# A change to a kernel

A Trainium2 kernel in raw Bass. Each change is traced through the code before it is run; then its result is given, and at the end why.

## The inputs

The reference program's inputs, by name, type and shape:

~~~text
L0_attn_x: float32 [8, 512, 128]
L0_attn_Wq: float32 [128, 128]
L0_attn_bq: float32 [128]
L0_attn_Wdown: float32 [128, 32]
L0_attn_bdown: float32 [32]
L0_attn_Wup: float32 [32, 256]
L0_attn_bup: float32 [256]
L0_attn_Wout: float32 [128, 128]
L0_attn_bout: float32 [128]
L0_ffn_ln1_weight: float32 [128]
L0_ffn_ln1_bias: float32 [128]
L0_ffn_ln2_weight: float32 [128]
L0_ffn_ln2_bias: float32 [128]
L0_ffn_qkv_weight: float32 [192, 128]
L0_ffn_proj_weight: float32 [128, 128]
L0_ffn_router_weight: float32 [128, 8]
L0_ffn_moe_w1: float32 [8, 128, 256]
L0_ffn_moe_w2: float32 [8, 256, 128]
~~~

## The kernel

This version passes the check below. Parts that the changes do not touch are left out, as marked.

~~~python
from contextlib import ExitStack
import numpy as np
import concourse.bass as bass
from concourse import mybir
F32 = mybir.dt.float32
BF16 = mybir.dt.bfloat16
U32 = mybir.dt.uint32
ALU = mybir.AluOpType
ACT = mybir.ActivationFunctionType
AX_X = mybir.AxisListType.X
P = 128
S, T, D = 8, 512, 128
TT = T // P
NT = S * TT
H, HD = 16, 8
LAT = 32
G, QH = 4, 4
GW = (QH + 2) * HD
QKV = G * GW
E, FF, TOPK = 8, 256, 2
FH = FF // P
CAP = int(np.ceil(S * T * TOPK / E * 1.25))
CT = CAP // P
SLOTS = E * CAP
EPS = 1e-5
SCALE = float(1.0 / np.sqrt(np.float32(HD)))
NEG = -3.0e38
CHUNK = S // 2
LOOP = range(3, 7)
HELPED_QK = [2, 1, 0] + [2] * len(LOOP) + [0]
HELPED_PV = range(2, 6)
SUMMED_QK, QK_TILES = (0, 1, 2, 7), 2
BUSY, FEW_TILES = range(2, 6), 2
BANKS = 4
def build(nc, x, wq, bq, wdown, bdown, wupk, wupv, wout, bout, ln1w, ln1b, ln2w, ln2b,
          wqkv, wproj, wrouter, w1, w2, cos, sin, identf, ones1, tri, allones, rev8, ebase, dump, out):
    slots_d = nc.dram_tensor("slot_rows", (SLOTS + S * T * TOPK, D), F32, kind="Internal").ap()
    expert_d = nc.dram_tensor("expert_rows", (SLOTS, D), F32, kind="Internal").ap()
    with ExitStack() as ctx:
        def sb(name, shape, dt=F32):
            return ctx.enter_context(nc.sbuf_tensor(name, shape, dt))
        def ps(name, shape, dt=F32):
            return ctx.enter_context(nc.psum_tensor(name, shape, dt))
        def sem(name):
            return ctx.enter_context(nc.semaphore(name))
        def room(of, at, *shape):
            n = int(np.prod(shape))
            names = [f"a{k}" for k in range(len(shape))]
            return of[:, at:at + n].rearrange(f"p ({' '.join(names)}) -> p {' '.join(names)}", **dict(zip(names, shape)))
        given = dict(identf=identf, ln1w=ln1w, ln1b=ln1b, wqkv=wqkv, wdown=wdown, bdown=bdown, wq=wq, bq=bq, ones1=ones1,
                     wupk=wupk, wupv=wupv, cos=cos, sin=sin, wproj=wproj, ln2w=ln2w, ln2b=ln2b, wrouter=wrouter,
# ... lines 52 to 56 left out
        C = {n: sb("c_" + n, sizes[n], BF16 if n in ("tri", "allones") else F32) for n in given}
# ... lines 58 to 100 left out
        UNIT = S * (S + 1) // 2 * QH * HD
        def from_key(kind, par, t):
            first = (t * S - t * (t - 1) // 2) * QH * HD
            return room(prod, (2 * kind + par) * 2 * UNIT, 2, UNIT)[:, :, first:first + (S - t) * QH * HD]
        sc = score[:, 0, 0:2 * S * S * QH].rearrange("p (l t s q) -> p l t s q", l=2, t=S, s=S)
        sc2 = score[:, 0, 2 * S * S * QH:].rearrange("p (l t s q) -> p l t s q", l=2, t=S, s=S)
# ... lines 107 to 121 left out
        names = """consts_in filled
# ... lines 123 to 126 left out
            route diff_done route_exp mask_done pos_ready index_done zero_done zero_out scattered
            prod_done sum_done help_qk help_pv score_done row_max row_diff row_exp row_sum row_inv score_sum value_prod value_part value_sum ao_done ao_ready aoT_done
            attn_ready attn_done
            part_ready part_kept
            tail_in gate_in f_step silu_done gate_done res_done""".split()
        W = {n: sem(n) for n in names}
# ... lines 133 to 135 left out
        def ev(half, par):
            return 2 * half + par
        def after(half, par):
            return (half, 1) if par == 0 else (half + 1, 0)
        def wait_past(eng, name, count):
            if not isinstance(count, int) or count > 0:
                eng.wait_ge(W[name] if isinstance(name, str) else name, count)
        def staggered(eng, first, second):
            first(0, 0, False)
            first(0, 1, False)
            second(0, 0, False)
            first(1, 0, True)
            second(0, 1, False)
            with eng.Fori(1, S // 2 - 1) as half:
                for par in range(2):
                    first(*after(half, par), True)
                    second(half, par, True)
            first(S // 2 - 1, 1, True)
            second(S // 2 - 1, 0, True)
            second(S // 2 - 1, 1, True)
        def in_pairs(eng, body, last=S):
            body(0, 0, False)
            body(0, 1, False)
            with eng.Fori(1, last // 2) as half:
                for par in range(2):
                    body(half, par, True)
        n_consts = 16 * len(given)
        chunks = [(i, min(T, CAP - i)) for i in range(0, CAP, T)]
        PARTS = 3 + 3 * FH + 3
        def fourth(eng, first, expert, attention):
            def with_experts(half, par):
                first(half + 2, par)
                expert(half, 0)
                expert(half, 1)
                attention(half + 2, par)
            for s in (0, 1):
                first(s, s)
                attention(s, s)
            with_experts(0, 0)
            with eng.Fori(0, E // 4 - 1) as j:
                with_experts(2 * j + 1, 1)
                with_experts(2 * j + 2, 0)
            with_experts(E // 2 - 1, 1)
            for s in (S - 2, S - 1):
                first(s, s % 2)
                attention(s, s % 2)
        def few(s):
            return TT if isinstance(s, int) and s not in BUSY else FEW_TILES
        def counted(s, of_batch):
            if isinstance(s, int):
                return sum(of_batch(i) for i in range(s))
            each = of_batch(LOOP.start)
            return each * s + (counted(LOOP.start, of_batch) - each * LOOP.start)
        helped_qk = lambda i: HELPED_QK[i]
        own_qk = lambda i: TT - HELPED_QK[i]
        vector_sums = lambda i: TT - 1 - (QK_TILES if i in SUMMED_QK else 0)
        def help_before(s, helped):
            return min(max(s - helped.start, 0), len(helped)) if isinstance(s, int) else s - helped.start
        def value_products(eng, half, par, lg):
            at = (2 * par + lg) * GW + (QH + 1) * HD
            for t in range(S):
                i = eng.tensor_tensor(from_key(1, par, t)[:, lg].rearrange("p (s q d) -> p s q d", q=QH, d=HD), sc2[:, lg, t, t:S, :].unsqueeze(3).broadcast_to([P, S - t, QH, HD]),
                                      qkv_t[:, t, half, at:at + HD].unsqueeze(1).unsqueeze(1).broadcast_to([P, S - t, QH, HD]), ALU.mult)
            return i
        def qk_product(eng, dst, s, sp, a):
            at = slice(a * D, (a + 1) * D)
            return eng.tensor_tensor(dst.rearrange("p (h g d) -> p h g d", h=H, g=H),
                                     q_all[:, s, at].rearrange("p (h d) -> p h d", d=HD).unsqueeze(2).broadcast_to([P, H, H, HD]),
                                     k_all[:, s, at].rearrange("p (g d) -> p g d", d=HD).unsqueeze(1).broadcast_to([P, H, H, HD]), ALU.mult)
        def qk_product_wide(eng, dst, s, sp, a):
            at = slice(a * D, (a + 1) * D)
            return eng.tensor_tensor(dst.rearrange("p (d h g) -> p d h g", h=H, g=H),
                                     q_all[:, s, at].rearrange("p (h d) -> p d h", d=HD).unsqueeze(3).broadcast_to([P, HD, H, H]),
                                     k_all[:, s, at].rearrange("p (g d) -> p d g", d=HD).unsqueeze(2).broadcast_to([P, HD, H, H]), ALU.mult)
        def pv_product(eng, s, sp, a):
            return eng.tensor_tensor(value_buf[a].rearrange("p (g h d) -> p g h d", g=H, h=H),
                                     score[:, sp, a * H * H:(a + 1) * H * H].rearrange("p (h g) -> p g h", g=H).unsqueeze(3)
                                     .broadcast_to([P, H, H, HD]),
                                     v_all[:, s, a * D:(a + 1) * D].rearrange("p (d g) -> p g d", g=H).unsqueeze(2)
                                     .broadcast_to([P, H, H, HD]), ALU.mult)
        @block.sync
        def _(sp):
            for s in range(S):
                sp.dma_start(xn_all[:, s], x[s].rearrange("(a p) d -> p a d", p=P)).then_inc(x_in[s // CHUNK], 16)
            for n, src in given.items():
                sp.dma_start(C[n][:], src).then_inc(W["consts_in"], 16)
            sp.wait_ge(W["zero_done"], 1)
            for k in range(CT):
                sp.dma_start(slots_d[k * E * P:(k + 1) * E * P, :].rearrange("(p a) d -> p a d", p=P),
                             zeros[:].broadcast_to([P, E, D])).then_inc(W["zero_out"], 16)
            def load(half, par):
                e = ev(half, par)
                sp.dma_start(w1_sb[:, par], w1[e]).then_inc(w_in[par], 16)
                sp.dma_start(w2_sb[:, par], w2[e].rearrange("(f p) d -> p f d", p=P)).then_inc(w_in[par], 16)
                sp.dma_start(xe[:, par], slots_d[bass.ds(e * CAP, CAP), :].rearrange("(a p) d -> p a d", p=P)).then_inc(xe_in[par], 16)
            def store(half, par):
                e = ev(half, par)
                sp.wait_ge(W["part_kept"], PARTS * (e + 1))
                sp.dma_start(expert_d[bass.ds(e * CAP, CAP), :].rearrange("(a p) d -> p a d", p=P), ye[:, par]).then_inc(ye_out[par], 16)
            sp.wait_ge(W["index_done"], 1)
            sp.wait_ge(W["z2_kept"], S)
            sp.wait_ge(W["scattered"], 16 * NT * TOPK)
            load(0, 0)
            load(0, 1)
            with sp.Fori(0, E // 2 - 1) as half:
                for par in range(2):
                    store(half, par)
                    load(half + 1, par)
            store(E // 2 - 1, 0)
            store(E // 2 - 1, 1)
            sp.wait_ge(W["score_done"], S)
            sp.wait_ge(W["score_sum"], QK_TILES * len(SUMMED_QK))
            sp.dma_start(xr, x.rearrange("s (a p) d -> p (s a) d", p=P).rearrange("p (s a) d -> p s a d", a=TT)).then_inc(W["tail_in"], 16)
            with sp.Fori(0, S // 2) as half:
                for par in range(2):
                    s = ev(half, par)
                    sp.wait_ge(W["res_done"], s + 1)
                    sp.dma_start(out[s].rearrange("(a p) d -> p a d", p=P), xr[:, s]).then_inc(y_out[par], 16)
            for par in range(2):
                sp.wait_ge(y_out[par], 16 * (S // 2))
        @block.vector
        def _(dve):
            V = nc.vector
# ... lines 259 to 263 left out
            def link(name, ins):
                ins.then_inc(W[name], 1)
                count[name] += 1
                dve.wait_ge(W[name], count[name])
            def statistics(first, last):
                with dve.Fori(first, last) as s:
                    for a in range(TT):
                        i = V.bn_stats(stat[:, s * TT + a, :], xn_all[:, s, a, :])
                    i.then_inc(W["moments"], 1)
                count["moments"] += last - first
                dve.wait_ge(W["moments"], count["moments"])
            def deviations(first, last, row, devs):
                J = slice(first * TT, last * TT)
# ... lines 277 to 336 left out
            def rotate_q(s, first):
                q = q_all[:, s, :]
                dve.wait_ge(W["q_done"], s + 1)
                if not first:
                    dve.wait_ge(W["rope_q"], s)
                V.tensor_tensor(t1[:, 0], q, C["cos"][:], ALU.mult)
                V.tensor_tensor(halves(t2[:, 0])[:, :, 0, :], halves(q)[:, :, 1, :], halves(C["sin"][:])[:, :, 0, :], ALU.mult)
                V.tensor_tensor(halves(t2[:, 0])[:, :, 1, :], halves(q)[:, :, 0, :], halves(C["sin"][:])[:, :, 1, :],
                                ALU.mult).then_inc(W["q_read"], 1)
                dve.wait_ge(W["q_read"], s + 1)
                V.tensor_tensor(q, t1[:, 0], t2[:, 0], ALU.add).then_inc(W["rope_q"], 1)
            in_pairs(dve, unit)
            rotate_q(S - 1, False)
            def rotated(half, par):
                s = ev(half, par)
                dve.wait_ge(W["rope_k"], s + 1)
                V.tensor_tensor(k_all[:, s, :], turned_k[par][0], turned_k[par][1], ALU.add).then_inc(W["roped_k"], 1)
            def residual(half, par, steady):
                s = ev(half, par)
                dve.wait_ge(W["proj_ready"], s + 1)
                V.tensor_tensor(xn_all[:, s], bank[2 + par][:].rearrange("p (a d) -> p a d", a=TT), xn_all[:, s], ALU.add).then_inc(W["h1_done"], 1)
                dve.wait_ge(W["h1_done"], s + 1)
                for a in range(TT):
                    i = V.bn_stats(stat[:, s * TT + a, :], xn_all[:, s, a, :])
                i.then_inc(W["moments"], 1)
                rotated(half, par)
# ... lines 363 to 374 left out
            def scores(s, sp):
# ... lines 376 to 382 left out
                def product(a):
                    (qk_product_wide if a < summed else qk_product)(V, prodA[:, buf[a], :], s, sp, a).then_inc(W["prod_done"], 1)
                def total(a):
                    nonlocal sums
                    if a < own:
                        dve.wait_ge(W["prod_done"], counted(s, own_qk) + order.index(a) + 1)
                        src = prodA[:, buf[a], :]
                    else:
                        dve.wait_ge(W["help_qk"], counted(s, helped_qk) + a - own + 1)
                        src = help_buf[kind][a]
                    i = V.tensor_reduce(score[:, sp, a * H * H:(a + 1) * H * H], src.rearrange("p (m d) -> p m d", d=HD), AX_X, ALU.add)
                    i.then_inc(W["score_done" if a == TT - 1 else "sum_done"], 1)
                    sums = sums + 1
                if kind > 0:
                    dve.wait_ge(W["sum_done"], sums)
                    dve.wait_ge(W["score_done"], s)
                    if kind - 1 in SUMMED_QK:
                        dve.wait_ge(W["score_sum"], QK_TILES * len([i for i in SUMMED_QK if i < kind]))
                product(0)
                if summed and own > 2:
                    product(2)
                    total(2)
                    dve.wait_ge(W["sum_done"], sums)
                    product(1)
                    if own > 3:
                        dve.wait_ge(W["score_sum"], QK_TILES * SUMMED_QK.index(kind) + 1)
                        product(3)
                    total(3)
                else:
                    product(1)
                    for a in range(summed, TT):
# ... lines 414 to 420 left out
            def step(ins):
                link("route", ins)
            lg = logit[:]
            full = lambda v: v[:].unsqueeze(2).broadcast_to([P, NT, E])
            each = lambda v: v[:].unsqueeze(1).broadcast_to([P, NT, E])
            dve.wait_ge(W["logit_kept"], 1)
            for k in range(TOPK):
# ... lines 428 to 435 left out
            dve.wait_ge(W["route_exp"], 1)
            step(V.tensor_scalar(tmp1[:], gate[:, 1, :], 1.0, None, ALU.add))
            step(V.reciprocal(gate[:, 0, :], tmp1[:]))
            step(V.tensor_tensor(gate[:, 1, :], gate[:, 1, :], gate[:, 0, :], ALU.mult))
# ... lines 440 to 451 left out
            place, fits = cum[:, src], cum[:, 1 - src]
            step(V.tensor_scalar(fits, place, float(CAP), None, ALU.is_lt))
            step(V.tensor_tensor(place, place, each(C["ebase"]), ALU.add))
            for k in range(TOPK):
# ... lines 456 to 466 left out
            V.tensor_copy(fit1[:], tmp1[:]).then_inc(W["index_done"], 1)
            def combine(half, par, steady):
                s = ev(half, par)
                h1 = xn_all[:, s]
                if steady:
                    dve.wait_ge(W["f_step"], 2 * s - 2)
                V.tensor_copy(gate_s[:, par], gate[:].rearrange("p k (s a) -> p k s a", a=TT)[:, :, s, :]).then_inc(W["gate_in"], 1)
                dve.wait_ge(W["gate_in"], s + 1)
                dve.wait_ge(gathered[par], 16 * TT * TOPK * (half + 1))
                for k in range(TOPK):
                    for a in range(TT):
                        i = V.scalar_tensor_tensor(h1[:, a, :], yg[:, s, a, k, :], gate_s[:, par, k, a:a + 1], h1[:, a, :], ALU.mult, ALU.add)
                    i.then_inc(W["f_step"], 1)
                    dve.wait_ge(W["f_step"], TOPK * s + k + 1)
            def made(s, helped):
                return TT * s - help_before(s, helped)
            rows = lambda v: v.rearrange("p (m g) -> p m g", g=H)
            def normalize(s, par):
                dve.wait_ge(W["value_sum"], s + 1)
                if few(s) < TT:
                    dve.wait_ge(W["value_part"], s - BUSY.start + 1)
                if not isinstance(s, int) or s >= 2:
                    dve.wait_ge(W["ao_ready"], s - 1)
                tiles = few(s)
                for src, a, b in ((bank[7][:].rearrange("p (a d) -> p a d", d=D), 0, tiles), (ao[:, par], tiles, TT)):
                    if b > a:
                        i = V.tensor_tensor(ao[:, par, a:b].rearrange("p a (h d) -> p (a h) d", d=HD),
                                            src[:, a:b].rearrange("p a (h d) -> p (a h) d", d=HD),
                                            hsum[:, par, a * H:b * H].unsqueeze(2).broadcast_to([P, (b - a) * H, HD]), ALU.mult)
                i.then_inc(W["ao_done"], 1)
            def branch_out(s):
                dve.wait_ge(W["attn_ready"], s + 1)
                V.tensor_tensor(q_all[:, s, :].rearrange("p (a d) -> p a d", a=TT), bank[4][:].rearrange("p (a d) -> p a d", a=TT),
                                C["bout"][:].unsqueeze(1).broadcast_to([P, TT, D]), ALU.add).then_inc(W["attn_done"], 1)
            def batch(par, s, helped, made_pv):
                later = lambda n: not isinstance(s, int) or s >= n
                dve.wait_ge(W["score_done"], s + 1)
                n = QK_TILES if isinstance(s, int) and s in SUMMED_QK else 0
                if n:
                    dve.wait_ge(W["score_sum"], QK_TILES * (SUMMED_QK.index(s) + 1))
                parts = [(rows(bank[5][:, 0:n * H * H]), 0, n)] * (n > 0) + [(rows(score[:, par, n * H * H:]), n, TT)]
                for src, a, b in parts:
# ... lines 509 to 514 left out
                i.then_inc(W["row_diff"], 1)
                if not isinstance(s, int) or s + 1 < S:
                    if later(1):
                        dve.wait_ge(W["value_prod"], made_pv)
                    if later(HELPED_PV.start + 1):
                        dve.wait_ge(W["help_pv"], help_before(s, HELPED_PV))
                    scores(s + 1, 1 - par)
                if later(2):
                    branch_out(s - 2)
                if later(1):
                    normalize(s - 1, 1 - par)
                dve.wait_ge(W["row_exp"], s + 1)
                if later(2):
                    dve.wait_ge(W["ao_done"], s - 1)
                V.tensor_reduce(hsum[:, par, :], rows(score[:, par]), AX_X, ALU.add).then_inc(W["row_sum"], 1)
                dve.wait_ge(W["row_sum"], s + 1)
                V.reciprocal(hsum[:, par, :], hsum[:, par, :]).then_inc(W["row_inv"], 1)
                if later(1):
                    dve.wait_ge(W["value_sum"], s)
                else:
                    dve.wait_ge(W["score_done"], 2)
                if later(BUSY.start + 1):
                    dve.wait_ge(W["value_part"], (s if not isinstance(s, int) else min(s, BUSY.stop)) - BUSY.start)
                if few(s) < TT:
                    dve.wait_ge(W["ao_ready"], s - 1)
                own = TT - 1 if helped else TT
                for a in range(own):
                    pv_product(V, s, par, a).then_inc(W["value_prod"], 1)
                for a in range(few(s), TT):
                    if a < own:
                        dve.wait_ge(W["value_prod"], made(s, HELPED_PV) + a + 1)
                    else:
                        dve.wait_ge(W["help_pv"], help_before(s, HELPED_PV) + 1)
                    i = V.tensor_reduce(ao[:, par, a, :], value_buf[a].rearrange("p (g m) -> p m g", g=H), AX_X, ALU.add)
                if few(s) < TT:
                    i.then_inc(W["value_part"], 1)
                dve.wait_ge(W["row_inv"], s + 1)
            def fixed(s):
                batch(s % 2, s, s in HELPED_PV, made(s, HELPED_PV))
            fixed(0)
            fixed(1)
            fixed(2)
            with dve.Fori(1, S // 2 - 2) as half:
                for par in (1, 0):
                    s = 2 * half + 2 - par
                    batch(par, s, True, made(s, HELPED_PV))
            fixed(S - 3)
            fixed(S - 2)
            in_pairs(dve, combine, S // 2)
            fixed(S - 1)
            def gated(half, par):
                s = ev(half, par)
                dve.wait_ge(W["silu_done"], s + 1)
                dve.wait_ge(W["attn_done"], s + 1)
                V.tensor_tensor(gb[:, par].rearrange("p a d -> p (a d)"), gb[:, par].rearrange("p a d -> p (a d)"), q_all[:, s, :], ALU.mult).then_inc(W["gate_done"], 1)
                dve.wait_ge(W["gate_done"], s + 1)
                dve.wait_ge(W["tail_in"], 16)
                V.tensor_tensor(xr[:, s], xr[:, s], gb[:, par], ALU.add).then_inc(W["res_done"], 1)
            branch_out(S - 2)
            normalize(S - 1, 1)
            with dve.Fori(S // 4, S // 2 - 1) as half:
                for par in range(2):
                    combine(half, par, True)
                    gated(2 * half - S // 2 + par, 0)
                    gated(2 * half - S // 2 + par, 1)
            branch_out(S - 1)
            for par in range(2):
                combine(S // 2 - 1, par, True)
                gated(S // 2 - 2 + par, 0)
                gated(S // 2 - 2 + par, 1)
        @block.tensor
        def _(pe):
            M = nc.tensor
            pe.wait_ge(W["consts_in"], n_consts)
            pe.wait_ge(W["filled"], 1)
            def transposes(dst, src):
                for a in range(TT):
                    i = M.transpose(dst[:, a * P:(a + 1) * P], src[:, a, :], C["identf"][:])
                return i
            def projected(dst, src, weight, width=D, stop=True):
                for a in range(TT):
                    i = M.matmul(dst[:, a * width:(a + 1) * width], src[:, a * P:(a + 1) * P], weight[:], start=True, stop=stop)
                return i
            def turn(s):
                pe.wait_ge(W["zb_done"], s + 1)
                if s >= 2:
                    pe.wait_ge(W["lnT_done"], s - 1)
                transposes(bank[s % 2], zb[:, s % CHUNK]).then_inc(W["zT_ready"], 1)
            def block_qkv(s):
                pe.wait_ge(W["lnT_done"], s + 1)
                if s >= 2:
                    pe.wait_ge(W["bqkv_done"], s - 1)
                for a in range(TT):
                    i = M.matmul(bank[2 + 2 * (s % 2) + a // 2][:, (a % 2) * QKV:(a % 2 + 1) * QKV], lnT[:, s % 2, a * P:(a + 1) * P],
                                 C["wqkv"][:], start=True, stop=True)
                i.then_inc(W["bqkv_ready"], 1)
            turn(0)
# ... lines 612 to 615 left out
            def turn_branch(half, par, steady):
                s = ev(half, par)
                pe.wait_ge(W["xnb_done"], s + 1)
                if steady or par:
                    pe.wait_ge(W["xnT_done"], s)
                transposes(bank[0], xnb[:, par]).then_inc(W["xnT_ready"], 1)
            def project_branch(half, par, steady):
                s = ev(half, par)
                later = steady or par
                pe.wait_ge(W["xnT_done"], s + 1)
                if later:
                    pe.wait_ge(W["lat_done"], s)
                M.matmul(bank[4][0:LAT, :], C["wdown"][:], xnT[:, par, :], start=True, stop=True).then_inc(W["lat_ready"], 1)
                if later:
                    pe.wait_ge(W["q_done"], s)
                for a in range(TT):
                    dst = bank[5][:, a * D:(a + 1) * D]
                    M.matmul(dst, xnT[:, par, a * P:(a + 1) * P], C["wq"][:], start=True, stop=False)
                    i = M.matmul(dst, C["ones1"][:], C["bq"][:], start=False, stop=True)
                i.then_inc(W["q_ready"], 1)
                pe.wait_ge(W["lat_done"], s + 1)
                if later:
                    pe.wait_ge(W["k_done"], s)
                projected(bank[6], latT[0:LAT + 1, par, :], C["wupk"]).then_inc(W["k_ready"], 1)
                if later:
                    pe.wait_ge(W["v_done"], s)
                projected(bank[7], latT[0:LAT + 1, par, :], C["wupv"]).then_inc(W["v_ready"], 1)
            def value_sums(half, par):
                u = ev(half, par)
                pe.wait_ge(W["pv_own"], u + 1)
                pe.wait_ge(W["pv_prod"], u + 1)
                wait_past(pe, "block_kept", u)
                total = bank[1][:].rearrange("p (l s w) -> p l s w", l=2, s=S)
                for t in range(S):
                    i = M.matmul(total[:, :, t:S, :], C["identf"][:], from_key(1, par, t).rearrange("p l (s w) -> p l s w", w=QH * HD),
                                 start=(t == 0), stop=(t == S - 1))
                i.then_inc(W["pv_ready"], 1)
            def second_stage(half, par, steady):
                turn_branch(half, par, steady)
                if steady or par:
                    value_sums(half if par else half - 1, 1 - par)
                project_branch(half, par, steady)
            pe.wait_ge(W["bqkv_done"], S)
            in_pairs(pe, second_stage)
            value_sums(S // 2 - 1, 1)
            def turn_block(half, par, steady):
                s = ev(half, par)
                pe.wait_ge(W["aoc_done"], s + 1)
                if steady:
                    pe.wait_ge(W["bT_done"], s - 1)
                transposes(bank[par], aoc[:, par]).then_inc(W["bT_ready"], 1)
            def project_block(half, par, steady):
                s = ev(half, par)
                pe.wait_ge(W["bT_done"], s + 1)
                if steady:
                    pe.wait_ge(W["h1_done"], s - 1)
                projected(bank[2 + par], bT, C["wproj"]).then_inc(W["proj_ready"], 1)
# ... lines 673 to 678 left out
            def turn_normed(s):
                pe.wait_ge(W["z2_done"], s + 1)
                if s >= 2:
                    pe.wait_ge(W["x2T_done"], s - 1)
                transposes(bank[4 + s % 2], zb[:, s % CHUNK]).then_inc(W["z2T_ready"], 1)
            turn_normed(0)
            for s in range(S):
# ... lines 686 to 688 left out
                projected(bank[6][:, s * TT * E:(s + 1) * TT * E], lnT[:, s % 2, :], C["wrouter"], E).then_inc(W["logit_ready"], 1)
            def sum_scores(s):
                if s > 0:
                    pe.wait_ge(W["row_diff"], s)
                for a in range(QK_TILES):
                    pe.wait_ge(W["prod_done"], counted(s, own_qk) + 1 + (0 if a == 0 else 1 if own_qk(s) == 2 else 2))
                    for d in range(HD):
                        i = M.matmul(bank[5][:, a * H * H:(a + 1) * H * H], C["identf"][:], prodA[:, a, d * H * H:(d + 1) * H * H],
                                     start=(d == 0), stop=(d == HD - 1))
                    i.then_inc(W["score_sum"], 1)
            pe.wait_ge(W["x2T_done"], S)
            sum_scores(0)
            pe.wait_ge(W["mask_done"], 1)
            mask = mask16[:].rearrange("p n e -> p (n e)")
            M.matmul(bank[0][:, 0:NT * E], C["tri"][:], mask, start=True, stop=True)
            M.matmul(bank[1][:, 0:NT * E], C["allones"][:], mask, start=True, stop=True).then_inc(W["pos_ready"], 1)
            pe.wait_ge(W["index_done"], 1)
            def expert(half, par):
                e = ev(half, par)
                def free(k):
                    if not isinstance(e, int) or PARTS * e + k >= BANKS:
                        pe.wait_ge(W["part_kept"], PARTS * e + k - BANKS + 1)
                    return bank[k % BANKS]
                pe.wait_ge(xe_in[par], 16 * (half + 1))
                pe.wait_ge(w_in[par], 32 * (half + 1))
                for q in range(3):
                    dst = free(q)
                    for a in range(4 * q, min(4 * q + 4, CT)):
                        i = M.transpose(dst[:, (a % 4) * P:(a % 4 + 1) * P], xe[:, par, a, :], C["identf"][:])
                    i.then_inc(W["part_ready"], 1)
                for f in range(FH):
                    for m, (at, n) in enumerate(chunks):
                        dst = free(3 + 3 * f + m)
                        pe.wait_ge(W["part_kept"], PARTS * e + m + 1)
                        M.matmul(dst[:, 0:n], w1_sb[:, par, f * P:(f + 1) * P], xeT[:, at:at + n],
                                 start=True, stop=True).then_inc(W["part_ready"], 1)
                for q in range(3):
                    dst = free(3 + 3 * FH + q)
                    pe.wait_ge(W["part_kept"], PARTS * e + 3 + 3 * (FH - 1) + q + 1)
                    for a in range(4 * q, min(4 * q + 4, CT)):
                        for f in range(FH):
                            i = M.matmul(dst[:, (a % 4) * P:(a % 4 + 1) * P], hT[:, f, a * P:(a + 1) * P],
                                         w2_sb[:, par, f, :], start=(f == 0), stop=(f == FH - 1))
                    i.then_inc(W["part_ready"], 1)
            def turn_out(s, par):
                pe.wait_ge(W["ao_done"], s + 1)
                wait_past(pe, "attn_done", s)
                transposes(bank[4], ao[:, par]).then_inc(W["ao_ready"], 1)
            def project_out(s):
                pe.wait_ge(W["aoT_done"], s + 1)
                projected(bank[4], aoT, C["wout"]).then_inc(W["attn_ready"], 1)
            def sum_values(s, tiles):
                wait_past(pe, "ao_done", s)
                for a in tiles:
                    alone = isinstance(s, int) and s not in HELPED_PV
                    if a == TT - 1 and not alone:
                        pe.wait_ge(W["help_pv"], help_before(s, HELPED_PV) + 1)
                    else:
                        pe.wait_ge(W["value_prod"], TT * s - help_before(s, HELPED_PV) + a + 1)
                    for g in range(H):
                        i = M.matmul(bank[7][:, a * D:(a + 1) * D], C["identf"][:], value_buf[a][:, g * D:(g + 1) * D],
                                     start=(g == 0), stop=(g == H - 1))
                return i
            def attention(s, par):
                later = not isinstance(s, int) or s >= 1
                if isinstance(s, int) and s + 1 in SUMMED_QK:
                    sum_scores(s + 1)
                if later:
                    turn_out(s - 1, 1 - par)
                tiles = range(few(s))
                last = sum_values(s, tiles[:2])
                if later:
                    project_out(s - 1)
                if few(s) > 2:
                    last = sum_values(s, tiles[2:])
                last.then_inc(W["value_sum"], 1)
            fourth(pe, lambda s, par: None, expert, attention)
            turn_out(S - 1, 1)
            project_out(S - 1)
        @block.scalar
        def _(act):
            A = nc.scalar
            def deviation(first, last, row, links):
                act.wait_ge(W["moments"], links)
                v = mom[:, row + 1, first * TT:last * TT]
                A.activation(v, v, ACT.Sqrt, bias=eps[:], scale=1.0 / D).then_inc(W["dev_done"], 1)
            act.wait_ge(W["filled"], 1)
            def root(c, row):
                deviation(c * CHUNK, (c + 1) * CHUNK, row, (2 * c + row // 2) * (CHUNK + 4) + CHUNK + 3)
            def keep_block_qkv(s):
                if s >= 2:
                    act.wait_ge(W["bqkv_ready"], s - 1)
                act.wait_ge(W["zT_ready"], s + 1)
                A.activation(lnT[:, s % 2, :], bank[s % 2][:], ACT.Identity, bias=C["ln1b"][:], scale=C["ln1w"][:]).then_inc(W["lnT_done"], 1)
                if s:
                    keep_qkv(s - 1)
            def keep_qkv(s):
                act.wait_ge(W["bqkv_ready"], s + 1)
                for k in range(2):
                    i = A.copy(qkv_t[:, s, 2 * k:2 * k + 2, :], bank[2 + 2 * (s % 2) + k][:, 0:2 * QKV].rearrange("p (a c) -> p a c", a=2))
                i.then_inc(W["bqkv_done"], 1)
# ... lines 790 to 800 left out
            def second_stage(half, par, steady):
# ... lines 802 to 811 left out
                if steady:
                    act.wait_ge(W["v_ready"], s - 1)
                if steady or par:
                    keep_sums(half if par else half - 1, 1 - par)
                act.wait_ge(W["lat_ready"], s + 1)
                A.activation(latT[0:LAT, par, :], bank[4][0:LAT, :], ACT.Identity, bias=C["bdown"][:]).then_inc(W["lat_done"], 1)
# ... lines 818 to 823 left out
            def keep_sums(half, par):
                u = ev(half, par)
                at = 2 * par * GW
                act.wait_ge(W["pv_ready"], u + 1)
                A.copy(qkv_t[:, :, half, at:at + 2 * GW].rearrange("p s (l w) -> p l s w", l=2)[:, :, :, 0:QH * HD],
                       bank[1][:].rearrange("p (l s w) -> p l s w", l=2, s=S)).then_inc(W["block_kept"], 1)
            act.wait_ge(W["zb_done"], S)
            act.wait_ge(W["zT_ready"], S)
            in_pairs(act, second_stage)
            keep_sums(S // 2 - 1, 1)
            def copy_block(half, par, steady):
                s = ev(half, par)
                if steady:
                    act.wait_ge(W["bT_ready"], s - 1)
                A.copy(aoc[:, par].rearrange("p a (g w) -> p a g w", g=G),
                       qkv_t[:, s].rearrange("p a (g w) -> p a g w", g=G)[:, :, :, 0:QH * HD]).then_inc(W["aoc_done"], 1)
            def keep_block(half, par, steady):
                s = ev(half, par)
                act.wait_ge(W["bT_ready"], s + 1)
                wait_past(act, "proj_ready", s)
                A.copy(bT, bank[par][:]).then_inc(W["bT_done"], 1)
# ... lines 845 to 857 left out
            act.wait_ge(W["index_done"], 1)
            def expert(half, par):
                e = ev(half, par)
                wait_past(act, "part_ready", PARTS * e)
# ... lines 862 to 868 left out
                        A.activation(hT[:, f, at:at + n], bank[k % BANKS][:, 0:n], ACT.Gelu_apprx_tanh).then_inc(W["part_kept"], 1)
                wait_past(act, ye_out[par], 16 * half)
                for q in range(3):
                    k = 3 + 3 * FH + q
                    n = min(4, CT - 4 * q)
                    act.wait_ge(W["part_ready"], PARTS * e + k + 1)
                    A.copy(ye[:, par, 4 * q:4 * q + n, :], bank[k % BANKS][:, 0:n * D].rearrange("p (a d) -> p a d", d=D)).then_inc(W["part_kept"], 1)
            def keep_attention(s):
                act.wait_ge(W["ao_ready"], s + 1)
                wait_past(act, "attn_ready", s)
                A.copy(aoT[:], bank[4][:]).then_inc(W["aoT_done"], 1)
            def exponentials(s, par):
                act.wait_ge(W["row_diff"], s + 1)
                A.activation(score[:, par, :], score[:, par, :], ACT.Exp, scale=SCALE).then_inc(W["row_exp"], 1)
            def attention(s, par):
                if not isinstance(s, int) or s >= 1:
                    keep_attention(s - 1)
            fourth(act, exponentials, expert, attention)
            keep_attention(S - 1)
            def silu(half, par, steady):
                s = ev(half, par)
                act.wait_ge(W["f_step"], TOPK * (s + 1))
                if steady:
                    act.wait_ge(W["res_done"], s - 1)
                A.activation(gb[:, par], xn_all[:, s], ACT.Silu).then_inc(W["silu_done"], 1)
            in_pairs(act, silu)
        @block.gpsimd
        def _(pool):
            Q = nc.gpsimd
            halves = lambda v: v.rearrange("p (m two f) -> p m two f", two=2, f=HD // 2)
            pool.wait_ge(W["consts_in"], n_consts)
            def key_products(half, par, steady):
                u = ev(half, par)
                if steady:
                    pool.wait_ge(W["qk_score"], u - 1)
                for lg in range(2):
                    at = (2 * par + lg) * GW
                    for t in range(S):
                        i = Q.tensor_tensor(from_key(0, par, t)[:, lg].rearrange("p (s q d) -> p s q d", q=QH, d=HD),
                                            qkv_t[:, t:S, half, at:at + QH * HD].rearrange("p s (q d) -> p s q d", d=HD),
                                            qkv_t[:, t, half, at + QH * HD:at + (QH + 1) * HD].unsqueeze(1).unsqueeze(1)
                                            .broadcast_to([P, S - t, QH, HD]), ALU.mult)
                i.then_inc(W["qk_prod"], 1)
            def own_values(half, par, steady):
                u = ev(half, par)
                if steady:
                    pool.wait_ge(W["pv_ready"], u - 1)
                pool.wait_ge(W["s_prob"], u + 1)
                value_products(Q, half, par, 1).then_inc(W["pv_prod"], 1)
            pool.wait_ge(W["bqkv_done"], S)
            pool.wait_ge(W["filled"], 1)
            staggered(pool, key_products, own_values)
            def rotate(half, par, steady):
                s = ev(half, par)
                k, (with_cos, with_sin) = k_all[:, s, :], turned_k[par]
                if steady:
                    pool.wait_ge(W["roped_k"], s - 1)
                pool.wait_ge(W["k_done"], s + 1)
                Q.tensor_tensor(with_cos, k, C["cos"][:], ALU.mult)
                Q.tensor_tensor(halves(with_sin)[:, :, 0, :], halves(k)[:, :, 1, :], halves(C["sin"][:])[:, :, 0, :], ALU.mult)
                Q.tensor_tensor(halves(with_sin)[:, :, 1, :], halves(k)[:, :, 0, :], halves(C["sin"][:])[:, :, 1, :],
                                ALU.mult).then_inc(W["rope_k"], 1)
            in_pairs(pool, rotate)
            def help_scores(s, par):
                kind = s if isinstance(s, int) else LOOP.start
                if kind > 1:
                    pool.wait_ge(W["score_done"], s)
                for a in range(TT - HELPED_QK[kind], TT):
                    qk_product(Q, help_buf[kind][a], s, par, a).then_inc(W["help_qk"], 1)
            def help_values(s, par):
                pool.wait_ge(W["value_sum"], s)
                if not isinstance(s, int) or s > BUSY.start:
                    pool.wait_ge(W["value_part"], s - BUSY.start)
                pool.wait_ge(W["row_exp"], s + 1)
                pv_product(Q, s, par, TT - 1).then_inc(W["help_pv"], 1)
            pool.wait_ge(W["pv_ready"], S)
            pool.wait_ge(W["qk_score"], S)
            for s in range(2):
                pool.wait_ge(W["roped_k"], s + 1)
                pool.wait_ge(W["rope_q"], s + 1)
                help_scores(s, s)
            pool.wait_ge(W["roped_k"], S)
            pool.wait_ge(W["rope_q"], S)
            pool.wait_ge(W["v_done"], S)
            pool.wait_ge(W["zero_out"], 16 * CT)
            pool.wait_ge(W["index_done"], 1)
            pool.wait_ge(W["z2_kept"], S)
            for k in range(TOPK):
                for n in range(NT):
                    Q.indirect_dma_start(slots_d, bass.IndirectOffsetOnAxis(ap=scatter_at[:, k, n:n + 1], axis=0),
                                         z2_all[:, n // TT, n % TT, :], None).then_inc(W["scattered"], 16)
            pool.wait_ge(W["scattered"], 16 * NT * TOPK)
            help_scores(3, 1)
            help_values(2, 0)
            with pool.Fori(1, S // 2 - 2) as half:
                for par in (1, 0):
                    s = 2 * half + 2 - par
                    help_scores(s + 1, 1 - par)
                    help_values(s, par)
            help_scores(S - 2, 0)
            help_values(S - 3, 1)
            for par in range(2):
                pool.wait_ge(ye_out[par], 16 * (E // 2))
            for s in range(S):
                if s >= 2:
                    pool.wait_ge(gathered[s % 2], 16 * TT * TOPK * (s // 2))
                for a in range(TT):
                    for k in range(TOPK):
                        n = s * TT + a
                        Q.indirect_dma_start(yg[:, s, a, k, :], None, expert_d,
                                             bass.IndirectOffsetOnAxis(ap=gather_at[:, k, n:n + 1], axis=0)).then_inc(gathered[s % 2], 16)
def kernel(L0_attn_x, L0_attn_Wq, L0_attn_bq, L0_attn_Wdown, L0_attn_bdown, L0_attn_Wup, L0_attn_bup, L0_attn_Wout,
           L0_attn_bout, L0_ffn_ln1_weight, L0_ffn_ln1_bias, L0_ffn_ln2_weight, L0_ffn_ln2_bias, L0_ffn_qkv_weight,
           L0_ffn_proj_weight, L0_ffn_router_weight, L0_ffn_moe_w1, L0_ffn_moe_w2):
    import concourse.bacc as bacc
    import ml_dtypes
    from concourse.bass_utils import run_bass_kernel_spmd
    wup = np.concatenate([np.asarray(L0_attn_Wup), np.asarray(L0_attn_bup)[None]]).reshape(LAT + 1, H, 2, HD)
    col = lambda v: np.asarray(v).reshape(-1, 1)
    own = np.ascontiguousarray
    freq = (1.0 / 10000.0 ** (np.arange(0, HD, 2, dtype=np.float32) / np.float32(HD))).astype(np.float32)
    angle = (np.arange(T, dtype=np.float32)[:, None] * freq).reshape(TT, P, 1, 1, HD // 2).transpose(1, 0, 2, 3, 4)
    table = lambda first, second: own(np.broadcast_to(np.concatenate([first, second], 3), (P, TT, H, 2, HD // 2)), np.float32).reshape(P, TT * D)
    bf16 = ml_dtypes.bfloat16
    token = np.arange(NT)[None, None, :] * P + np.arange(P)[:, None, None]
    arrays = dict(
        x=np.asarray(L0_attn_x), wq=np.asarray(L0_attn_Wq), bq=np.asarray(L0_attn_bq)[None], wdown=np.asarray(L0_attn_Wdown),
        bdown=col(L0_attn_bdown), wupk=own(wup[:, :, 0].reshape(LAT + 1, D)), wupv=own(wup[:, :, 1].transpose(0, 2, 1)).reshape(LAT + 1, D),
        wout=np.asarray(L0_attn_Wout), bout=np.asarray(L0_attn_bout),
# ... lines 998 to 1003 left out
        rev8=np.tile(np.arange(E, 0, -1, dtype=np.float32), (P, 1)),
        ebase=np.tile(np.arange(E, dtype=np.float32) * CAP, (P, 1)),
        dump=(SLOTS + TOPK * token + np.arange(TOPK)[None, :, None]).reshape(P, -1).astype(np.float32),
    )
    nc = bacc.Bacc("TRN2", target_bir_lowering=False, num_devices=1)
    aps = {n: nc.dram_tensor(f"in_{n}", a.shape, mybir.dt.from_np(a.dtype), kind="ExternalInput").ap() for n, a in arrays.items()}
    out = nc.dram_tensor("out", (S, T, D), F32, kind="ExternalOutput").ap()
    build(nc, **aps, out=out)
    r = run_bass_kernel_spmd(nc, [{f"in_{n}": a for n, a in arrays.items()}], core_ids=[0])
    return r.results[0]["out"]
~~~

## The check

Each version is built for the chip and then run in the instruction-level simulator with its race detector on. The run must end, and the outputs must be finite and agree with the reference within bounds. A version can fail by a data race, a semaphore race, a deadlock, NaN or inf, wrong values, a read of memory that it has not written, or a refusal by the build. The simulator fills memory that was never written with NaN and refuses most reads of bytes that still belong to an earlier tile.

## Change 1, to the kernel above

~~~diff
--- before.py
+++ after.py
@@ -26,11 +26,11 @@
 SCALE = float(1.0 / np.sqrt(np.float32(HD)))
 NEG = -3.0e38
 CHUNK = S // 2
-LOOP = range(3, 7)
-HELPED_QK = [2, 1, 0] + [2] * len(LOOP) + [0]
+LOOP = range(4, 7)
+HELPED_QK = [2, 1, 0, 0] + [2] * len(LOOP) + [0]
 HELPED_PV = range(2, 6)
-SUMMED_QK, QK_TILES = (0, 1, 2, 7), 2
-BUSY, FEW_TILES = range(2, 6), 2
+SUMMED_QK, QK_TILES = (0, 1, 2, 3, 7), 2
+FEW_IN, FEW_TILES = (2, 3, 4, 5, 7), 2
 BANKS = 4
 def build(nc, x, wq, bq, wdown, bdown, wupk, wupv, wout, bout, ln1w, ln1b, ln2w, ln2b,
           wqkv, wproj, wrouter, w1, w2, cos, sin, identf, ones1, tri, allones, rev8, ebase, dump, out):
@@ -180,7 +180,7 @@
                 first(s, s % 2)
                 attention(s, s % 2)
         def few(s):
-            return TT if isinstance(s, int) and s not in BUSY else FEW_TILES
+            return TT if isinstance(s, int) and s not in FEW_IN else FEW_TILES
         def counted(s, of_batch):
             if isinstance(s, int):
                 return sum(of_batch(i) for i in range(s))
@@ -189,6 +189,8 @@
         helped_qk = lambda i: HELPED_QK[i]
         own_qk = lambda i: TT - HELPED_QK[i]
         vector_sums = lambda i: TT - 1 - (QK_TILES if i in SUMMED_QK else 0)
+        def few_before(s):
+            return len([i for i in FEW_IN if i < s]) if isinstance(s, int) else s - FEW_IN[0]
         def help_before(s, helped):
             return min(max(s - helped.start, 0), len(helped)) if isinstance(s, int) else s - helped.start
         def value_products(eng, half, par, lg):
@@ -484,7 +486,7 @@
             def normalize(s, par):
                 dve.wait_ge(W["value_sum"], s + 1)
                 if few(s) < TT:
-                    dve.wait_ge(W["value_part"], s - BUSY.start + 1)
+                    dve.wait_ge(W["value_part"], few_before(s) + 1)
                 if not isinstance(s, int) or s >= 2:
                     dve.wait_ge(W["ao_ready"], s - 1)
                 tiles = few(s)
@@ -533,8 +535,8 @@
                     dve.wait_ge(W["value_sum"], s)
                 else:
                     dve.wait_ge(W["score_done"], 2)
-                if later(BUSY.start + 1):
-                    dve.wait_ge(W["value_part"], (s if not isinstance(s, int) else min(s, BUSY.stop)) - BUSY.start)
+                if later(FEW_IN[0] + 1):
+                    dve.wait_ge(W["value_part"], few_before(s))
                 if few(s) < TT:
                     dve.wait_ge(W["ao_ready"], s - 1)
                 own = TT - 1 if helped else TT
@@ -570,18 +572,20 @@
                 dve.wait_ge(W["gate_done"], s + 1)
                 dve.wait_ge(W["tail_in"], 16)
                 V.tensor_tensor(xr[:, s], xr[:, s], gb[:, par], ALU.add).then_inc(W["res_done"], 1)
-            branch_out(S - 2)
-            normalize(S - 1, 1)
             with dve.Fori(S // 4, S // 2 - 1) as half:
                 for par in range(2):
                     combine(half, par, True)
                     gated(2 * half - S // 2 + par, 0)
                     gated(2 * half - S // 2 + par, 1)
+            branch_out(S - 2)
+            normalize(S - 1, 1)
+            combine(S // 2 - 1, 0, True)
+            gated(S // 2 - 2, 0)
+            gated(S // 2 - 2, 1)
             branch_out(S - 1)
-            for par in range(2):
-                combine(S // 2 - 1, par, True)
-                gated(S // 2 - 2 + par, 0)
-                gated(S // 2 - 2 + par, 1)
+            combine(S // 2 - 1, 1, True)
+            gated(S // 2 - 1, 0)
+            gated(S // 2 - 1, 1)
         @block.tensor
         def _(pe):
             M = nc.tensor
@@ -751,8 +755,6 @@
                 return i
             def attention(s, par):
                 later = not isinstance(s, int) or s >= 1
-                if isinstance(s, int) and s + 1 in SUMMED_QK:
-                    sum_scores(s + 1)
                 if later:
                     turn_out(s - 1, 1 - par)
                 tiles = range(few(s))
@@ -762,7 +764,10 @@
                 if few(s) > 2:
                     last = sum_values(s, tiles[2:])
                 last.then_inc(W["value_sum"], 1)
-            fourth(pe, lambda s, par: None, expert, attention)
+            def next_scores(s, par):
+                if isinstance(s, int) and s + 1 in SUMMED_QK:
+                    sum_scores(s + 1)
+            fourth(pe, next_scores, expert, attention)
             turn_out(S - 1, 1)
             project_out(S - 1)
         @block.scalar
@@ -937,8 +942,8 @@
                     qk_product(Q, help_buf[kind][a], s, par, a).then_inc(W["help_qk"], 1)
             def help_values(s, par):
                 pool.wait_ge(W["value_sum"], s)
-                if not isinstance(s, int) or s > BUSY.start:
-                    pool.wait_ge(W["value_part"], s - BUSY.start)
+                if not isinstance(s, int) or s > FEW_IN[0]:
+                    pool.wait_ge(W["value_part"], few_before(s))
                 pool.wait_ge(W["row_exp"], s + 1)
                 pv_product(Q, s, par, TT - 1).then_inc(W["help_pv"], 1)
             pool.wait_ge(W["pv_ready"], S)
@@ -958,7 +963,6 @@
                     Q.indirect_dma_start(slots_d, bass.IndirectOffsetOnAxis(ap=scatter_at[:, k, n:n + 1], axis=0),
                                          z2_all[:, n // TT, n % TT, :], None).then_inc(W["scattered"], 16)
             pool.wait_ge(W["scattered"], 16 * NT * TOPK)
-            help_scores(3, 1)
             help_values(2, 0)
             with pool.Fori(1, S // 2 - 2) as half:
                 for par in (1, 0):
~~~

### Trace

1. The diff, in order.
- Constants: `LOOP` becomes range(4, 7), and `HELPED_QK` becomes [2,1,0,0,2,2,2,0]. `SUMMED_QK` gains 3. `BUSY` is replaced by `FEW_IN` (2,3,4,5,7).
- `few` tests `FEW_IN`, and `few_before` is new. It feeds the `value_part` waits in `normalize`, `batch` and `help_values`.
- DVE tail: `branch_out(6)` and `normalize(7)` move behind the `Fori` of `combine`/`gated`, and the last pair is unrolled. This touches bank 4, `ao`, `attn_done`, `ao_done`, `silu_done` and `res_done`.
- PE: `sum_scores(s + 1)` moves from `attention` to `first` of `fourth` (bank 5, `prodA`, `score_sum`).
- Pool: `help_scores(3, 1)` is removed (`help_buf`, `help_qk`).

2. Do the help counts agree? On Pool, `help_scores` runs for 0 and 1, then for 4 and 5 in the one trip of `Fori(1, 2)`, then for 6. The increments are 2,1,0,0,2,2,2, which matches `HELPED_QK`. For a symbolic s, `counted` of the helped tiles is 2s + (3 - 8), so s=4 gives 3 and s=5 gives 5, both correct. `own_qk` is 2,3,4,4,2,2,2,4. Symbolically it is 2s + (13 - 8), so s=4 gives 13, which is correct. These counts close.

3. Does `few_before` match? `value_part` is incremented once each in batches 2,3,4,5,7.
- Batch 3 waits 1, batch 4 waits 2, batch 5 waits 3, and batches 6 and 7 wait 4.
- `normalize(7)` waits 4+1=5, and batch 7 supplies the fifth.
- On Pool, `help_values(3)` waits 1, 4 waits 2, and 5 waits 3.
- Batch 7 writes `ao[:, 1, 2:4]` after `ao_ready` 6, so the transpose of batch 5 out of that half is complete.

These close.

4. Does the moved `sum_scores` still run in time? `first` gets 0 and 1 (sums 1 and 2), then `half + 2` = 2 (sum 3), symbolic values for 3 and 4 (none), 5 (none, since 6 is not summed), 6 (sum 7) and 7 (8 is not in the tuple). `sum_scores(3)` waits for `row_diff` 3 and `prod_done` 9+1 and 9+3. DVE batch 2 supplies these: after `row_diff` it calls `scores(3)`, where `own` is 4, so the products go 0, 2, 1, 3. Tile 1 is the third product, which matches +2. Before `product(3)` DVE waits `score_sum` 2*3+1=7, which is the first tile sum of batch 3. PE reaches that sum after `attention(1)`. `attention(1)` needs `ao_done` 1 from `normalize(0)` in DVE batch 1 and the products of batch 1, all before batch 2. There is no cycle here.

5. Who reads the sums of batch 3? `batch` takes `n = QK_TILES if isinstance(s, int) and s in SUMMED_QK else 0`. Batch 3 is still issued inside `with dve.Fori(1, S // 2 - 2)`, with `s = 2 * half + 2 - par`, which is a loop value and not an int. So n is 0, and `parts` takes every tile from `score[:, 1]`. `scores(3)` has `kind` 3 and, as summed, totals only tiles 2 and 3 (`vector_sums` gives 3-2=1 beside the `score_done` one). Tiles 0 and 1 lie in bank 5. `score[:, 1, 0:512]` still holds what batch 1 left, its exponentials. Those bytes were written, so they are finite, and batch 3 gets wrong probabilities. This is a wrong-value fault if the run reaches its end. Part of `scores` and of the differences is left out, but the choice of source is printed.

6. Does `scores(4)` overwrite `prodA` too early? `kind` is 4, so `kind - 1 in SUMMED_QK` holds and the wait is `score_sum` 2*4=8, after both sums of batch 3. Closed for DVE. The layout of `help_buf` is in left-out lines, so its overlap with `prodA` cannot be judged.

7. The DVE tail. Before it, batches 1 to 7 have called `normalize(0)` to `normalize(6)`, so `ao_done` is 7. Batches 2 to 7 have called `branch_out(0)` to `branch_out(5)`, so `attn_done` is 6. Now comes `Fori(2, 3)`, with half=2 and par=0: `combine(2, 0, True)` waits `f_step` 2*4-2=6. `in_pairs(dve, combine, S // 2)` has made 8 of these, so it passes. The gathers need `ye_out`, which the expert stores supply. Then `gated(0, 0)` waits `silu_done` 1 and `attn_done` 1. Attention is satisfied with 6.

8. Who gives `silu_done` 1? Only `silu` on ACT. The ACT order is `fourth(act, exponentials, expert, attention)`, then `keep_attention(S - 1)`, then `in_pairs(act, silu)`. `keep_attention(7)` begins with `act.wait_ge(W["ao_ready"], 8)`. ACT's calls in `fourth` cover only `keep_attention(0)` to `keep_attention(6)`, and no `silu` stands before that wait.

9. Who gives `ao_ready` 8? `turn_out` on PE increments it once per call. Calls 0 to 6 are in `attention(1)` to `attention(7)`, and the eighth is `turn_out(S - 1, 1)`. That call waits `pe.wait_ge(W["ao_done"], 8)`. `ao_done` comes only from `normalize`, whose eighth call is `normalize(S - 1, 1)` on DVE, now placed after the `Fori` that contains `gated(0, 0)`.

10. The cycle is: DVE waits `silu_done` 1; ACT waits `ao_ready` 8 in front of the first `silu`; PE waits `ao_done` 8; DVE would raise it only after its `gated` calls. Could anything pass these waits? An engine's waits are met in its own program order, and no other line increments these three semaphores. Before the change, `normalize(7)` stood ahead of the loop, so `ao_done` reached 8 first. The cycle depends on no timing.

11. Remaining places. The unrolled last pair keeps the gated batches 4,5 and 6,7, and `branch_out(7)` stands before `gated` 7. SP waits `score_sum` 2*5=10, which equals the PE total for five summed batches. Both close.

12. Weighing. The stale scores of batch 3 are certain, but they show only in outputs, and `out` is never finished. The cycle of steps 7 to 10 stops DVE, ACT and PE on every schedule before any `res_done`. A race through the unseen buffer layout remains only a possibility. The forecast is a deadlock at `gated(0, 0)`.

Verdict before the run: it deadlocks (chance of passing: 2 in 100).

### Result

The version deadlocked.

~~~text
DeadlockException: Deadlock detected!
simulate(): machine quiescent with 5 timeline(s) still parked — deadlock:
  Core 0: ACT waits for PE, PE waits for DVE, DVE waits for ACT.
  The program has branches, so an instruction said to be still to come may never run.
  Core 0: ACT is stuck at I-3873 (EventSemaphore, just before kernel.py:884): ao_ready (Sem173) is 7 and must be >= 8. PE I-3330 (Matmult, kernel.py:596) would add 1, but comes 4 instructions after I-3326, where PE is stuck.
  Core 0: PE is stuck at I-3326 (EventSemaphore, just before kernel.py:596): ao_done (Sem172) is 7 and must be >= 8. DVE I-1783 (TensorTensor, kernel.py:495) would add 1, but comes 31 instructions after I-1738, where DVE is stuck.
  Core 0: DVE is stuck at I-1738 (EventSemaphore, just before kernel.py:571): silu_done (Sem182) is 0 and must be >= 1. ACT I-3876 (Activation, kernel.py:898) would add 1, but comes 3 instructions after I-3873, where ACT is stuck; 3 more instructions would add to it.
  Core 0: PL is stuck at I-5092 (EventSemaphore, just after kernel.py:982): barrier_Pool_Activation_PE_DVE_SP_gather (Sem96) is 0 and must be >= 4. SP I-5089 (Drain) would add 1, but comes 9 instructions after I-5103, where SP is stuck; 3 more instructions would add to it.
  Core 0: SP is stuck at I-5103 (FusedRegOps, just before kernel.py:255): res_done (Sem184) is 0 and must be >= 1. DVE I-1742 (TensorTensor, kernel.py:574) would add 1, but comes 3 instructions after I-1738, where DVE is stuck; 7 more instructions would add to it.
~~~

## Trying a fix

Steps 7 to 10 name this cycle: `silu_done` 0 of 1, `ao_ready` 7 of 8, `ao_done` 7 of 8. The repair must put early `silu` calls before `keep_attention(S - 1)`, which keeps the new DVE order. Step 5's fault needs mending too: batch 3 must be an int.

~~~diff
--- before.py
+++ after.py
@@ -557,8 +557,8 @@
             fixed(1)
             fixed(2)
-            with dve.Fori(1, S // 2 - 2) as half:
-                for par in (1, 0):
-                    s = 2 * half + 2 - par
-                    batch(par, s, True, made(s, HELPED_PV))
+            fixed(3)
+            with dve.Fori(LOOP.start // 2, S // 2 - 1) as half:
+                s = 2 * half
+                batch(0, s, True, made(s, HELPED_PV))
             fixed(S - 3)
             fixed(S - 2)
@@ -890,5 +890,6 @@
                     keep_attention(s - 1)
             fourth(act, exponentials, expert, attention)
-            keep_attention(S - 1)
+            act.wait_ge(W["value_sum"], S)
+            act.wait_ge(W["value_part"], len(FEW_IN))
             def silu(half, par, steady):
                 s = ev(half, par)
@@ -897,5 +898,9 @@
                     act.wait_ge(W["res_done"], s - 1)
                 A.activation(gb[:, par], xn_all[:, s], ACT.Silu).then_inc(W["silu_done"], 1)
-            in_pairs(act, silu)
+            in_pairs(act, silu, S // 2)
+            keep_attention(S - 1)
+            with act.Fori(S // 4, S // 2) as half:
+                for par in range(2):
+                    silu(half, par, True)
         @block.gpsimd
         def _(pool):
~~~

ACT gives `silu_done` 1 to 4 before it waits for `ao_ready` 8, so DVE leaves its loop and reaches `normalize(7)`; `silu` 4 to 7 follow. The waits for `value_sum` 8 and `value_part` 5 are supplied by batch 7 without any `silu`. `fixed(3)` reads bank 5. The main risk is the unseen placement of `gb`: `silu` now writes it before `ao` is finished, and shared bytes would race. Chance of passing: 77 in 100.

The patched version passed the check.

The pass confirms that four `silu` calls ahead of `keep_attention(S - 1)` break the cycle; the patched version was not run on a chip. The new `value_sum` and `value_part` waits guard a guessed placement of `gb`, which is in left-out lines, and no run shows that they are needed. They order silus 0 and 1, which otherwise wait only for `f_step`, after the value sums of batch 7. "batch 3 must be an int" is no proven fault: its one-trip loop likely gave an int already.

## Why change 1 failed

Each engine meets its waits in program order, so moving `normalize(S - 1, 1)` behind a loop that waits on ACT is safe only if nothing that ACT runs earlier needs that call. In the kernel before the change it stood ahead of the loop.

The early silus need `f_step` up to 8, already supplied by the four earlier `combine` calls, and `res_done` up to 2, from the loop itself.

A chip would hang too (not run): the debugging page of the Trainium skill names unsatisfiable semaphore waits as a cause of hangs.

The trace in hindsight. The trace's forecast was right, by the right cause: steps 7 to 10 decided it.

Step 5 is likely false where it says "which is a loop value and not an int", "So n is 0" and "batch 3 gets wrong probabilities". It rested on a guess, that the one-trip `Fori(1, S // 2 - 2)` yields a non-int. In the failing run DVE's wait I-1738, also inside a one-trip loop, is a plain EventSemaphore, while SP's I-5103, in a four-trip loop, is FusedRegOps. So a one-trip loop likely gives an int, and n was already 2. Step 12 repeats the error with "The stale scores of batch 3 are certain". The symbolic cases in steps 2 and 4 share the guess, but their counts hold.

The try took step 5 over. Its `fixed(3)` likely changes nothing, and the pass of the patched version does not show that it was needed, since the failing run stopped before any output could be compared.

Step 6 left the `help_buf` layout open; the passing run reports no race there.

To carry over. When a block that raises one semaphore is moved behind a wait on another engine, follow that wait through the other engines' program order and check that none stands behind the moved increment. Before treating a loop value as non-int in `isinstance(s, int)` tests, count the loop's trips and look for evidence of how a one-trip loop is built.
